# A change to a kernel

A Trainium2 kernel in raw Bass. Each change is traced through the code before it is run; then its result is given, and at the end why.

## The inputs

The reference program's inputs, by name, type and shape:

~~~text
L0_attn_x: float32 [16, 512, 128]
L0_attn_basis: float32 [128, 128]
L0_attn_q_coeffs: float32 [32, 128]
L0_attn_k_coeffs: float32 [32, 128]
L0_attn_v_coeffs: float32 [32, 128]
L0_attn_o_coeffs: float32 [32, 128]
L0_attn_decay_logit: float32 []
L0_attn_out_scale: float32 []
L0_ffn_router_w: float32 [128, 4]
L0_ffn_router_b: float32 [4]
L0_ffn_load_balancer: float32 [4]
L0_ffn_sw_w1: float32 [128, 512]
L0_ffn_sw_w3: float32 [128, 512]
L0_ffn_sw_w2: float32 [512, 128]
L0_ffn_me_eq_w: float32 [128, 128]
L0_ffn_me_eq_b: float32 [128]
L0_ffn_me_wv: float32 [128, 128]
L0_ffn_me_bv: float32 [128]
L0_ffn_me_wo: float32 [128, 128]
L0_ffn_me_bo: float32 [128]
L0_ffn_me_c1w: float32 [128, 256]
L0_ffn_me_c1b: float32 [256]
L0_ffn_me_c2w: float32 [256, 128]
L0_ffn_me_c2b: float32 [128]
L0_ffn_ce_syn_w: float32 [128, 128]
L0_ffn_ce_syn_b: float32 [128]
L0_ffn_ce_wv: float32 [128, 128]
L0_ffn_ce_bv: float32 [128]
L0_ffn_ce_wo: float32 [128, 128]
L0_ffn_ce_bo: float32 [128]
L0_ffn_ce_n1g: float32 [128]
L0_ffn_ce_n1b: float32 [128]
L0_ffn_ce_f1w: float32 [128, 256]
L0_ffn_ce_f1b: float32 [256]
L0_ffn_ce_f2w: float32 [256, 128]
L0_ffn_ce_f2b: float32 [128]
L0_ffn_ce_n2g: float32 [128]
L0_ffn_ce_n2b: float32 [128]
L0_ffn_ce_gen_w: float32 [128, 128]
L0_ffn_ce_gen_b: float32 [128]
L0_ffn_ml_w1: float32 [128, 512]
L0_ffn_ml_b1: float32 [512]
L0_ffn_ml_w2: float32 [512, 128]
L0_ffn_ml_b2: float32 [128]
~~~

## The kernel

This version passes the check below. Parts that the changes do not touch are left out, as marked.

~~~python
from contextlib import ExitStack
import concourse.bass as bass
from concourse import mybir
F32 = mybir.dt.float32
F32R = mybir.dt.float32r
I32 = mybir.dt.int32
ALU = mybir.AluOpType
ACT = mybir.ActivationFunctionType
AX = mybir.AxisListType
P = 128
GROUPS = 16
T = 512
NT = T // P
PAIRS = GROUPS // 2
C = 32
E = 4
I = 512
EPS = 1e-5
DMA_INC = 16
LOADS = [
    [("ce_x0", P + 1), ("ce_wv", P), ("ce_wo", P)],
    [("basisT", P), ("qkT", 4 * C), ("vcT", C), ("ocT", C), ("router", E)],
# ... lines 23 to 27 left out
COL, LOAD_OF, SPAN = {}, {}, []
# ... lines 29 to 36 left out
WCOLS = _at
VECS = ["me_bv", "me_bo", "me_c1b0", "me_c1b1", "ce_bv", "ce_bo", "n1g", "n1b", "f1b0", "f1b1", "f2b",
        "n2g", "n2b", "ml_b10", "ml_b11", "ml_b12", "ml_b13", "ml_b2"]
ROWS = {"gen_b": (0, P), "router_b": (P, E), "balancer": (P + E, E), "decay_logit": (P + 2 * E, 1),
        "out_scale": (P + 2 * E + 1, 1), "me_c2b": (P + 2 * E + 2, P)}
RCOLS = 2 * (P + E + 1)
# ... lines 43 to 46 left out
SCOLS = _at
WEIGHT_SPLITS = [(SPLIT["w1"], "sw_w1", 2 * I), (SPLIT["ml"], "ml_w1", I + 2 * P), (SPLIT["f2"], "f2w", 2 * P + I)]
FIRST_SPLITS = 2
EX_BANK = {3: 0, 0: 1, 2: 1, 1: 0}
LOGW = P + E
TOKW = LOGW + 2 * C
B = 32
BEHIND = NT - 1
SWAPS = P // B
ZEROTH = BEHIND * P - 1
DIAGONALS = ZEROTH + 1 + 2 * P
UNITS = ["tok0", "tok1", "tok2", "tok3", "a0", "b0", "c0", "c1", "c2", "c3", "st", "sc",
         "a1", "b1", "f1_0", "f1_1", "a2", "b2", "a3", "b3", "e3", "f2", "m0", "m1"]
NU = len(UNITS)
BANKS = 4
assert 2 * NU % BANKS == 0
class Group:
    def __init__(self, pair, off):
        self.pair, self.off = pair, off
        self.par = off % 2
    def next(self):
        return Group(self.pair, self.off + 1)
    def prev(self):
        return Group(self.pair, self.off - 1)
    def count(self, per, n):
        return self.pair * (2 * per) + (self.off * per + n)
    def half(self, per, n):
        return self.pair * per + (self.off // 2 * per + n)
    def index(self):
        return self.pair * 2 + self.off
    def bank(self, unit):
        return (NU * self.off + UNITS.index(unit)) % BANKS
    def uses_before(self, unit):
        return self.pair * (2 * NU // BANKS) + (NU * self.off + UNITS.index(unit)) // BANKS
def two_more(g):
    return not (isinstance(g.pair, int) and g.pair == PAIRS - 1)
def wait(eng, sem, value):
    if not isinstance(value, int) or value > 0:
        eng.wait_ge(sem, value)
def build(nc: bass.Bass, x: bass.AP, weights: bass.AP, vecs: bass.AP, rows: bass.AP, out: bass.AP):
    with ExitStack() as ctx:
        def sb(name, shape, dt=F32):
            return ctx.enter_context(nc.sbuf_tensor(name, shape, dt))
        def sem(name):
            return ctx.enter_context(nc.semaphore(name))
        W = sb("W", [P, WCOLS])
        VEC = sb("VEC", [P, len(VECS)])
        ROW = sb("ROW", [P, RCOLS])
        WH = sb("WH", [P, SCOLS], F32R)
        WL = sb("WL", [P, SCOLS], F32R)
        TH = sb("TH", [P, TOKW], F32R)
        TL = sb("TL", [P, TOKW], F32R)
# ... lines 99 to 104 left out
        earlier = sb("earlier", [P, E, E])
# ... lines 106 to 115 left out
        X = [sb(f"X{k}", [P, NT, P]) for k in range(2)]
        OUT = [sb(f"OUT{k}", [P, NT, P]) for k in range(2)]
# ... lines 118 to 128 left out
        Q = sb("Q", [3 * C, T], F32R)
        K = sb("K", [3 * C, T], F32R)
# ... lines 131 to 138 left out
        e3b = sb("e3b", [P, NT, P])
        e3t = sb("e3t", [P, NT, P])
        ub = sb("ub", [P, NT, P])
        ut = sb("ut", [P, NT, P])
        bias1, bias2 = (sb(name, [P, NT, P]) for name in ("bias1", "bias2"))
        h2 = sb("h2", [P, T])
        h2h = sb("h2h", [P, T], F32R)
        h2l = sb("h2l", [P, T], F32R)
# ... lines 147 to 149 left out
        negmean = {k: sb(f"negmean_{k}", [P, NT]) for k in "xc"}
        veps = {k: sb(f"veps_{k}", [P, NT]) for k in "xcu"}
        rstd = {k: sb(f"rstd_{k}", [P, NT]) for k in "xcu"}
        more = sb("more", [P, NT, E, E])
        lean = sb("lean", [P, NT, E])
        tlean = sb("tlean", [P, NT, E])
        half = sb("half", [P, NT, E])
        coef = [sb(f"coef{k}", [P, NT, E]) for k in range(2)]
# ... lines 158 to 162 left out
        gen_s = sb("gen_s", [P, P])
        bcast = sb("bcast", [P, 3, P])
        pr = sb("pr", [P, NT, P])
        gate = sb("gate", [P, 4, T])
        S = [ctx.enter_context(nc.psum_tensor(f"S{b}", [P, T], F32)) for b in range(BANKS)]
        TR = ctx.enter_context(nc.psum_tensor("TR", [P, T], F32))
        EX = [ctx.enter_context(nc.psum_tensor(f"EX{b}", [P, NT, P], F32)) for b in range(2)]
        ATT = ctx.enter_context(nc.psum_tensor("ATT", [P, NT, P], F32))
        LAST1 = [EX[EX_BANK[0]][:, 0, :], EX[EX_BANK[3]][:, 0, :], ATT[:, 0, :], S[0][:, 0:P]]
        qk_bank = ATT[:, :, :].rearrange("p t n -> p (t n)")
        turning = [nc.dram_tensor(f"turning{n}", (P, NT, P), F32, kind="Internal").ap() for n in range(3)]
# ... lines 174 to 201 left out
        e3_kept = sem("e3_kept")
# ... lines 203 to 222 left out
        lean_ready = sem("lean_ready")
        tlean_ready = sem("tlean_ready")
# ... lines 225 to 228 left out
        hid_low = sem("hid_low")
        u_stats = sem("u_stats")
        u_rstd = sem("u_rstd")
        ex_ready = [sem(f"ex_ready{e}") for e in range(E)]
        ex_taken = [sem(f"ex_taken{e}") for e in range(E)]
        biases_added = sem("biases_added")
        route_step = sem("route_step")
        hid3_high = sem("hid3_high")
        hid3_low = sem("hid3_low")
        e3_swapped = sem("e3_swapped")
        u_kept = sem("u_kept")
        u_swapped = sem("u_swapped")
        u_whole = sem("u_whole")
        u_scaled = sem("u_scaled")
        u_turned = sem("u_turned")
        u_read = sem("u_read")
        last_tile = sem("last_tile")
# ... lines 246 to 248 left out
        def w(name, first=0, width=None):
            at, full = COL[name]
            return W[:, at + first:at + first + (full if width is None else width)]
        def vec(name):
            n = VECS.index(name)
            return VEC[:, n:n + 1]
        def row(name):
            at, width = ROWS[name]
            return ROW[:, at:at + width]
        ALL = [S[0], S[1], S[2], S[3], EX[0], EX[1], ATT]
        flat = [b[:, :] if len(b.shape) == 2 else b[:, :, :].rearrange("p t n -> p (t n)") for b in ALL]
        FIRST = ["ce1", "oT", "qkv", "ce", "ce_b"]
        MM = FIRST + ["me1", "gen", "me2", "gen_b", "me", "me_b"]
        TAKEN = [name for name in MM if name not in ("ce1", "oT")]
        SETUP_EX = {"me1": 1, "gen": 0, "me2": 1, "gen_b": 0, "me": 1, "me_b": 1}
        bank_of = [n % len(ALL) if n < len(FIRST) else ALL.index(EX[SETUP_EX[MM[n]]]) for n in range(len(MM))]
        def prod(name, rows_=P, cols=P):
            if name == "me_b":
                return flat[bank_of[MM.index("me")]][:, 2 * P:2 * P + 2]
            return flat[bank_of[MM.index(name)]][0:rows_, 0:cols]
        block = ctx.enter_context(nc.Block())
        def turns(eng, turn, tail):
            turn(Group(0, 0), True, False)
            turn(Group(0, 1), False, False)
            with eng.Fori(1, PAIRS - 1) as i:
                turn(Group(i, 0), False, False)
                turn(Group(i, 1), False, False)
            turn(Group(PAIRS - 1, 0), False, False)
            turn(Group(PAIRS - 1, 1), False, True)
            tail(Group(PAIRS - 1, 1))
        @block.sync
        def _(sp):
            def load_x(g):
                sp.dma_start(X[g.par][:, :, :], x[g.index()].rearrange("(t p) h -> p t h", p=P)) \
                    .then_inc(x_loaded[g.par], DMA_INC)
            load_x(Group(0, 0))
            for n, (a, b) in enumerate(SPAN):
                sp.dma_start(W[:, a:b], weights[:, a:b]).then_inc(w_loaded[n], DMA_INC)
            load_x(Group(0, 1))
            for name in ("gen_b", "me_c2b"):
                at, width = ROWS[name]
                sp.dma_start(row(name), rows[0:1, at:at + width].broadcast_to([P, width])) \
                    .then_inc(bias_rows_loaded, DMA_INC)
            sp.wait_ge(decay_step, DECAY_STEPS)
            diagonals = falling[:, :]
            source, start = diagonals.tensor, diagonals.offset + ZEROTH
# ... lines 295 to 298 left out
            for n in range(BEHIND):
                sp.dma_start(reach[n * C:(n + 1) * C, :], bass.AP(source, start - (P - 1) - n * P,
                                                                  [diagonals.ap[0], [0, C], [1, BEHIND * P]])) \
                    .then_inc(mask_loaded, DMA_INC)
            def swap_back(dst, way, done):
                for j in range(SWAPS):
                    sp.dma_start(dst[j * B:(j + 1) * B, :, :].rearrange("p t (i q) -> p t i q", q=B),
                                 bass.AP(way.tensor, way.offset + j * B, [[T, B], [P, NT], [B * T, P // B], [1, B]])) \
                        .then_inc(done, DMA_INC)
            def swap_x(g):
                sp.wait_ge(x_normed, g.count(NT, NT))
                sp.dma_start(turning[0], xn[:, :, :]).then_inc(x_kept, DMA_INC)
                sp.wait_ge(x_kept, g.prev().count(DMA_INC, DMA_INC))
                swap_back(xb, turning[0], x_swapped)
            def swap_e3_and_u(g):
                b = g.bank("e3")
                sp.wait_ge(released[b], g.uses_before("e3") + 1)
                sp.dma_start(turning[1], e3T[:, :, :]).then_inc(e3_kept, DMA_INC)
                b = g.bank("f2")
                sp.wait_ge(released[b], g.uses_before("f2") + 1)
                sp.dma_start(turning[2], u[:, :].rearrange("p (t n) -> p t n", t=NT)).then_inc(u_kept, DMA_INC)
                sp.wait_ge(u_kept, g.count(DMA_INC, DMA_INC))
                swap_back(ub, turning[2], u_swapped)
                sp.wait_ge(e3_kept, g.count(DMA_INC, DMA_INC))
                swap_back(e3b, turning[1], e3_swapped)
            def store(g):
                sp.wait_ge(ex_taken[3], g.count(1, 1))
                sp.dma_start(out[g.index()].rearrange("(t p) h -> p t h", p=P), OUT[g.par][:, :, :]) \
                    .then_inc(out_stored[g.par], DMA_INC)
            def turn(g, first, last):
                if not first:
                    swap_e3_and_u(g.prev())
                if not last:
                    swap_x(g.next())
                if two_more(g):
                    sp.wait_ge(att_added, g.count(1, 1))
                    load_x(Group(g.pair, g.off + 2))
                if not first:
                    store(g.prev())
            def last_store(g):
                half = NT // 2
                for n in range(2):
                    sp.wait_ge(last_mixed, (n + 1) * half)
                    sp.dma_start(out[g.index()].rearrange("(t p) h -> p t h", p=P)[:, n * half:(n + 1) * half, :],
                                 OUT[g.par][:, n * half:(n + 1) * half, :]).then_inc(out_stored[g.par], DMA_INC)
            turns(sp, turn, last_store)
            for k in range(2):
                sp.wait_ge(out_stored[k], DMA_INC * (PAIRS + k))
        @block.gpsimd
        def _(pool):
            steps = [0]
            def const(ins):
                steps[0] += 1
                ins.then_inc(pool_const, 1)
                pool.wait_ge(pool_const, steps[0])
# ... lines 354 to 364 left out
            def root(k):
                pool.tensor_tensor(veps[k][:, :], mv[k][:, :, 1], eps4[:, :], ALU.add)
                pool.tensor_tensor(negmean[k][:, :], mv[k][:, :, 0], minus1[:, :], ALU.mult)
                pool.drain()
                return pool.tensor_tensor(rstd[k][:, :], veps[k][:, :], nhalf[:, :], ALU.pow)
            def norm(k, src, dst, done):
                root(k)
                pool.drain()
                for t in range(NT):
                    pool.tensor_scalar(dst[:, t, :], src[:, t, 0:P], negmean[k][:, t:t + 1], rstd[k][:, t:t + 1],
                                       ALU.add, ALU.mult).then_inc(done, 1)
            def norm_x(g):
                pool.wait_ge(x_stats, g.count(1, 1))
                norm("x", X[g.par], xn, x_normed)
            pool.wait_ge(x_stats, 1)
            root("x").then_inc(first_root, 1)
            def low_weights(splits):
                for n in splits:
                    first_col, name, width = WEIGHT_SPLITS[n]
                    pool.wait_ge(split_high, n + 1)
                    src = w(name, 0, width)
                    cols = slice(first_col, first_col + width)
                    pool.tensor_tensor(WL[:, cols], src, WH[:, cols], ALU.subtract).then_inc(split_low, 1)
            pool.wait_ge(x_normed, NT)
            low_weights(range(FIRST_SPLITS))
            def turn(g, first, last):
                pool.wait_ge(c_stats, g.count(1, 1))
                norm("c", pl, n1, c_normed)
                if first:
                    low_weights(range(FIRST_SPLITS, len(WEIGHT_SPLITS)))
                    norm_x(g.next())
                if not first:
                    root_u(g.prev())
                for j in range(4):
                    pool.wait_ge(hid3_high, g.count(4, j + 1))
                    pool.tensor_tensor(hid3l[:, j, :], hid[3][:, j, :], hid3h[:, j, :], ALU.subtract) \
                        .then_inc(hid3_low, 1)
                pool.wait_ge(hid_high, g.count(1, 1))
                for j in range(2):
                    pool.tensor_tensor(hidl[:, j, :], hid[2][:, j, :], hidh[:, j, :], ALU.subtract) \
                        .then_inc(hid_low, 1)
                add_biases(g, first)
                if two_more(g):
                    norm_x(Group(g.pair, g.off + 2))
            def add_biases(g, first):
                if first:
                    pool.wait_ge(bias_rows_loaded, 2 * DMA_INC)
                    pool.wait_ge(setup_took, TAKEN.index("gen_b") + 1)
                pool.wait_ge(att_added, g.count(1, 1))
                pool.wait_ge(route_step, g.count(ROUTE_STEPS, ROUTE_STEPS))
                wide = [P, NT, P]
                pool.tensor_tensor(bias1[:, :, :], row("me_c2b").unsqueeze(1).broadcast_to(wide),
                                   coef[g.par][:, :, 1:2].broadcast_to(wide), ALU.mult)
                pool.tensor_tensor(bias2[:, :, :], gen_bias[:, :].unsqueeze(1).broadcast_to(wide),
                                   coef[g.par][:, :, 2:3].broadcast_to(wide), ALU.mult)
                pool.drain()
                pool.tensor_tensor(bias1[:, :, :], bias1[:, :, :], bias2[:, :, :], ALU.add)
                pool.drain()
                ins = pool.tensor_tensor(OUT[g.par][:, :, :], OUT[g.par][:, :, :], bias1[:, :, :], ALU.add)
                ins.then_inc(biases_added, 1)
            def root_u(g):
                pool.wait_ge(u_stats, g.count(1, 1))
                pool.tensor_tensor(veps["u"][:, :], mv["u"][:, :, 1], eps4[:, :], ALU.add)
                pool.drain()
                pool.tensor_tensor(rstd["u"][:, :], veps["u"][:, :], nhalf[:, :], ALU.pow).then_inc(u_rstd, 1)
            turns(pool, turn, root_u)
        @block.scalar
        def _(act):
            small = slice(P, P + 2 * E + 2)
            act.dma_start(ROW[:, small], rows[0:1, small].broadcast_to([P, 2 * E + 2])).then_inc(row_loaded, DMA_INC)
            act.dma_start(VEC[:, :], vecs).then_inc(vec_loaded, DMA_INC)
            act.wait_ge(row_loaded, DMA_INC)
            act.activation(table_pick[:, :], row("decay_logit"), ACT.Gelu)
            act.activation(decay[:, :], row("decay_logit"), ACT.Tanh, scale=0.5).then_inc(decay_tanh, 1)
            def take_x(g):
                act.wait_ge(x_turned, g.count(1, 1))
                act.copy(xh[g.par][:, :], TR[:, :]).then_inc(x_high, 1)
            def high_weights(n):
                first_col, name, width = WEIGHT_SPLITS[n]
                act.wait_ge(w_loaded[LOAD_OF[name]], DMA_INC)
                src = w(name, 0, width)
                act.copy(WH[:, first_col:first_col + width], src).then_inc(split_high, 1)
# ... lines 447 to 476 left out
            def turn(g, first, last):
                def unit(name):
                    act.wait_ge(unit_ready, g.count(NU, UNITS.index(name) + 1))
                    return S[g.bank(name)], released[g.bank(name)]
                def half_gate(j):
                    a, _ = unit(f"a{j}")
                    act.activation(th[:, j, :], a[:, :], ACT.Tanh, scale=0.5).then_inc(th_ready, 1)
# ... lines 484 to 520 left out
                act.wait_ge(released[g.bank("f1_1")], g.uses_before("f1_1") + 1)
                act.copy(hidh[:, :, :], hid[2][:, :, :]).then_inc(hid_high, 1)
                half_gate(2)
                act.wait_ge(lean_ready, g.count(1, 1))
                act.activation(tlean[:, :, :], lean[:, :, :], ACT.Tanh).then_inc(tlean_ready, 1)
                half_gate(3)
                if not last:
                    take_x(g.next())
                wait(act, ex_ready[3], g.count(1, 0))
                e3, free = unit("e3")
                act.activation(e3T[:, :, :].rearrange("p t n -> p (t n)"), e3[:, :], ACT.Identity, bias=vec("ml_b2")).then_inc(free, 1)
                for j in range(2):
                    m, free = unit(f"m{j}")
                    act.activation(hid[1][:, j, :], m[:, :], ACT.Gelu, bias=me_b[:, j:j + 1]).then_inc(free, 1)
            turns(act, turn, lambda g: None)
        @block.vector
        def _(dve):
            chain = [0]
            def link(ins):
                chain[0] += 1
                ins.then_inc(setup_dve, 1)
                dve.wait_ge(setup_dve, chain[0])
            def x_moments(g):
                dve.wait_ge(x_loaded[g.par], g.half(DMA_INC, DMA_INC))
                for t in range(NT):
                    dve.bn_stats(stats["x"][:, t, :], X[g.par][:, t, :])
                dve.drain()
                for t in range(NT):
                    ins = dve.bn_aggr(mv["x"][:, t, :], stats["x"][:, t, :])
                ins.then_inc(x_stats, 1)
            step = [0]
            def decay_link(ins):
                step[0] += 1
                ins.then_inc(decay_step, 1)
                dve.wait_ge(decay_step, step[0])
# ... lines 556 to 570 left out
            def product(name):
                assert TAKEN[taken[0]] == name
                dve.wait_ge(setup_mm, MM.index(name) + 1)
                taken[0] += 1
            def took(ins):
                ins.then_inc(setup_took, 1)
                dve.wait_ge(setup_took, taken[0])
# ... lines 578 to 595 left out
            def x_low(g):
                dve.wait_ge(x_high, g.count(1, 1))
                dve.tensor_tensor(xl[g.par][:, :], TR[:, :], xh[g.par][:, :], ALU.subtract).then_inc(x_split, 1)
# ... lines 599 to 602 left out
            def found_rest(g):
                dve.wait_ge(found_taken, g.count(1, 1))
                dve.tensor_tensor(foundl[:, :], ATT[:, 0, :], foundh[:, :], ALU.subtract).then_inc(found_low, 1)
            def fold_first():
                dve.wait_ge(w_loaded[LOAD_OF["me_x0"]], DMA_INC)
                product("me1")
                dve.tensor_scalar(me_x1[:, P:P + 1], prod("me1", cols=P + 1)[:, P:P + 1], vec("me_bv"), None, ALU.add)
                took(dve.tensor_copy(me_x1[:, 0:P], prod("me1")))
                product("gen")
                took(dve.tensor_copy(gen_c[:, :], prod("gen")))
            def fold_second():
                product("me2")
                dve.tensor_scalar(me_x2[:, P:P + 1], prod("me2", cols=P + 1)[:, P:P + 1], vec("me_bo"), None, ALU.add)
                took(dve.tensor_copy(me_x2[:, 0:P], prod("me2")))
                product("gen_b")
                dve.wait_ge(bias_rows_loaded, 2 * DMA_INC)
                took(dve.tensor_tensor(gen_bias[:, :], prod("gen_b"), row("gen_b"), ALU.add))
            def fold_last():
                me = slice(SPLIT["me"], SPLIT["me"] + 2 * P)
                product("me")
                dve.wait_ge(setup_mm, len(MM))
                link(dve.tensor_copy(WH[:, me], prod("me", cols=2 * P)))
                took(dve.tensor_tensor(WL[:, me], prod("me", cols=2 * P), WH[:, me], ALU.subtract))
                product("me_b")
                took(dve.tensor_tensor(me_b[:, :], prod("me_b", cols=2),
                                       VEC[:, VECS.index("me_c1b0"):VECS.index("me_c1b0") + 2], ALU.add))
            def mix(g, e, added, count=None, src=None):
                dve.wait_ge(ex_ready[e], g.count(1, 1))
                dve.wait_ge(added, g.count(1, 1) if count is None else count)
                for t in range(NT):
                    ins = dve.scalar_tensor_tensor(out=OUT[g.par][:, t, :], in0=(src or EX[EX_BANK[e]])[:, t, :],
                                                   scalar=coef[g.par][:, t, e:e + 1], in1=OUT[g.par][:, t, :],
                                                   op0=ALU.mult, op1=ALU.add)
                ins.then_inc(ex_taken[e], 1)
            def expert2_coefs(g):
                dve.wait_ge(u_rstd, g.count(1, 1))
                dve.tensor_tensor(coef_r[:, :], coef[g.par][:, :, 2], rstd["u"][:, :], ALU.mult).then_inc(u_scaled, 1)
            def expert2(g):
                dve.wait_ge(u_scaled, g.count(1, 1))
                dve.wait_ge(ex_ready[2], g.count(1, 1))
                dve.wait_ge(ex_taken[1], g.count(1, 1))
                for t in range(NT):
                    ins = dve.scalar_tensor_tensor(out=OUT[g.par][:, t, :], in0=EX[EX_BANK[2]][:, t, :],
                                                   scalar=coef_r[:, t:t + 1], in1=OUT[g.par][:, t, :],
                                                   op0=ALU.mult, op1=ALU.add)
                ins.then_inc(ex_taken[2], 1)
            def expert0(g):
                mix(g, 0, biases_added)
            def expert1(g):
                mix(g, 1, ex_taken[0])
            def u_turn(g):
                dve.wait_ge(u_swapped, g.count(SWAPS * DMA_INC, SWAPS * DMA_INC))
                dve.transpose(ut[:, :, :].rearrange("p t n -> p (t n)"), ub[:, :, :].rearrange("p t n -> p (t n)")) \
                    .then_inc(u_whole, 1)
            def u_moments(g):
                dve.wait_ge(u_whole, g.count(1, 1))
                for t in range(NT):
                    dve.bn_stats(stats["u"][:, t, :], ut[:, t, :])
            def last_u_moments():
                dve.wait_ge(u_turned, 1)
                for t in range(NT):
                    ins = dve.bn_stats(stats["u"][:, t, :], ATT[:, t, :])
                ins.then_inc(u_read, 1)
            def u_combine(g):
                dve.drain()
                for t in range(NT):
                    ins = dve.bn_aggr(mv["u"][:, t, :], stats["u"][:, t, :])
                ins.then_inc(u_stats, 1)
            def turn_next(g):
                dve.wait_ge(route_step, g.count(ROUTE_STEPS, ROUTE_STEPS - 1))
                dve.wait_ge(h2_ready, g.count(1, 1))
                dve.wait_ge(x_swapped, g.count(SWAPS * DMA_INC, SWAPS * DMA_INC))
                dve.transpose(TR[:, :], xb[:, :, :].rearrange("p t n -> p (t n)")).then_inc(x_turned, 1)
            def turn(g, first, last):
                def unit(name):
                    dve.wait_ge(unit_ready, g.count(NU, UNITS.index(name) + 1))
                    return S[g.bank(name)], released[g.bank(name)]
                def masked_scores():
                    sc, free = unit("sc")
                    dve.tensor_tensor(pr[:, :, :], sc[:, :].rearrange("p (s t) -> p s t", s=NT),
                                      mask[:, :].unsqueeze(1).broadcast_to([P, NT, P]), ALU.mult).then_inc(free, 1)
                def silu(j):
                    dve.wait_ge(th_ready, g.count(4, j + 1))
                    a, a_free = S[g.bank(f"a{j}")], released[g.bank(f"a{j}")]
                    dve.scalar_tensor_tensor(out=gate[:, j, :], in0=th[:, j, :], scalar=1.0, in1=a[:, :],
                                             op0=ALU.add, op1=ALU.mult).then_inc(a_free, 1)
                    b, b_free = unit(f"b{j}")
                    dve.wait_ge(a_free, g.uses_before(f"a{j}") + 1)
                    dve.tensor_tensor(hid[0][:, j, :], gate[:, j, :], b[:, :], ALU.mult).then_inc(b_free, 1)
                rs = [0]
                def route(ins):
                    rs[0] += 1
                    ins.then_inc(route_step, 1)
                    dve.wait_ge(route_step, g.count(ROUTE_STEPS, rs[0]))
                logit = pl[:, :, P:P + E]
                same = TR[:, 0:NT * E * E].rearrange("p (t e f) -> p t e f", t=NT, e=E)
                again, rank, top = (TR[:, (E + n) * NT * E:(E + n + 1) * NT * E].rearrange("p (t e) -> p t e", t=NT)
                                    for n in range(3))
                topsum = TR[:, (E + 3) * NT * E:(E + 3) * NT * E + NT]
                mine = again.unsqueeze(3).broadcast_to([P, NT, E, E])
                other = logit.unsqueeze(2).broadcast_to([P, NT, E, E])
                for t in range(NT):
                    dve.wait_ge(kv_taken, g.count(NT, t + 1))
# ... lines 706 to 715 left out
                dve.wait_ge(qk_high, g.count(2, 1))
                dve.tensor_tensor(Q[C:2 * C, :], qk_bank[C:2 * C, :], Q[C:2 * C, :], ALU.subtract)
                silu(0)
                if not first:
                    u_turn(g.prev())
                dve.wait_ge(qk_high, g.count(2, 2))
                dve.tensor_tensor(K[2 * C:3 * C, :], qk_bank[3 * C:4 * C, :], K[C:2 * C, :], ALU.subtract) \
                    .then_inc(qk_split, 1)
                if not first:
                    u_moments(g.prev())
                    u_combine(g.prev())
                if first:
                    x_moments(g.next())
                if first:
# ... lines 730 to 741 left out
                silu(1)
                if not first:
                    expert1(g.prev())
                    expert2_coefs(g.prev())
                if first:
                    found_rest(g)
                route(dve.tensor_copy(again, logit))
                route(dve.tensor_tensor(same, other, mine, ALU.is_equal))
                route(dve.tensor_tensor(same, same,
                                        earlier[:, :, :].unsqueeze(1).broadcast_to([P, NT, E, E]), ALU.mult))
                route(dve.tensor_tensor(more[:, :, :, :], other, mine, ALU.is_gt))
                route(dve.tensor_tensor(same, more[:, :, :, :], same, ALU.add))
                if not first:
                    found_rest(g)
                route(dve.tensor_reduce(rank, same, AX.X, ALU.add))
                route(dve.scalar_tensor_tensor(out=top, in0=rank, scalar=1.5, in1=logit,
                                               op0=ALU.is_lt, op1=ALU.mult))
                route(dve.tensor_reduce(topsum, top, AX.X, ALU.add))
                dve.scalar_tensor_tensor(out=lean[:, :, :], in0=topsum.unsqueeze(2).broadcast_to([P, NT, E]),
                                         scalar=-0.5, in1=logit, op0=ALU.mult, op1=ALU.add).then_inc(lean_ready, 1)
                route(dve.tensor_scalar(half[:, :, :], rank, 1.5, 0.5, ALU.is_lt, ALU.mult))
                if not first:
                    expert2(g.prev())
                wait(dve, out_stored[g.par], g.half(DMA_INC, 0))
                dve.wait_ge(att_ready, g.count(1, 1))
                dve.tensor_tensor(OUT[g.par][:, :, :], ATT[:, :, :], X[g.par][:, :, :], ALU.add) \
# ... lines 768 to 771 left out
                silu(3)
                if not first and not last:
                    turn_next(g)
                if not first:
                    wait(dve, ex_taken[3], g.prev().count(1, 0))
                    dve.wait_ge(e3_swapped, g.prev().count(SWAPS * DMA_INC, SWAPS * DMA_INC))
                    dve.transpose(e3t[:, :, :].rearrange("p t n -> p (t n)"), e3b[:, :, :].rearrange("p t n -> p (t n)")) \
                        .then_inc(ex_ready[3], 1)
                if first:
                    turn_next(g)
                if not first:
                    mix(g.prev(), 3, ex_taken[2], src=e3t)
                dve.wait_ge(tlean_ready, g.count(1, 1))
                route(dve.scalar_tensor_tensor(out=coef[g.par][:, :, :], in0=tlean[:, :, :], scalar=1.0,
                                               in1=half[:, :, :], op0=ALU.add, op1=ALU.mult))
                f2, free = unit("f2")
                dve.scalar_tensor_tensor(out=u[:, :], in0=f2[:, :], scalar=vec("f2b"), in1=h2[:, :],
                                         op0=ALU.add, op1=ALU.add).then_inc(free, 1)
                if not last:
                    x_low(g.next())
# ... lines 792 to 796 left out
            def tail(g):
                last_u_moments()
                u_combine(g)
                def zero(t):
                    dve.wait_ge(last_zero, t + 1)
                    dve.scalar_tensor_tensor(out=OUT[g.par][:, t, :], in0=S[t][:, 0:P],
                                             scalar=coef[g.par][:, t, 0:1], in1=OUT[g.par][:, t, :],
                                             op0=ALU.mult, op1=ALU.add).then_inc(last_step, 1)
                dve.wait_ge(ex_taken[3], g.count(1, 1))
                zero(0)
                zero(1)
                dve.wait_ge(u_rstd, g.count(1, 1))
                dve.tensor_tensor(coef_r[:, :], coef[g.par][:, :, 2], rstd["u"][:, :], ALU.mult).then_inc(last_step, 1)
                dve.wait_ge(ex_ready[2], g.count(1, 1))
                dve.wait_ge(last_step, 3)
                for t in range(NT):
                    dve.scalar_tensor_tensor(out=OUT[g.par][:, t, :], in0=TR[:, t * P:(t + 1) * P],
                                             scalar=coef_r[:, t:t + 1], in1=OUT[g.par][:, t, :],
                                             op0=ALU.mult, op1=ALU.add).then_inc(last_step, 1)
                dve.wait_ge(last_step, 6)
                zero(2)
# ... lines 818 to 827 left out
        def _(pe):
            done = [0]
            def setup(name, n_out, lhsT, rhs=None, rows_=P):
                assert MM[done[0]] == name
                before = [n for n in range(done[0]) if bank_of[n] == bank_of[done[0]]]
                if before:
                    after(MM[before[-1]])
                pairs = ((lhsT, rhs),) if rhs is not None else lhsT
                for n, (a, b) in enumerate(pairs):
                    ins = pe.matmul(prod(name, rows_, n_out), a, b, start=(n == 0), stop=(n == len(pairs) - 1))
                ins.then_inc(setup_mm, 1)
                done[0] += 1
            def after(name):
                pe.wait_ge(setup_took, TAKEN.index(name) + 1)
# ... lines 842 to 851 left out
            def idle_products(count, cols):
                for _ in range(count):
                    pe.matmul(ATT[:, 0, :][:, 0:cols], ident[:, :], W[:, 0:cols], start=True, stop=True)
            def turn_x(g):
                for t in range(NT):
                    pe.wait_ge(x_normed, g.count(NT, t + 1))
                    ins = pe.transpose(TR[:, t * P:(t + 1) * P], xn[:, t, :], ident[:, :])
                ins.then_inc(x_turned, 1)
# ... lines 860 to 862 left out
            def fold_first():
                pe.wait_ge(w_loaded[LOAD_OF["me_x0"]], DMA_INC)
                setup("me1", P + 1, w("me_wv"), w("me_x0"))
                pe.wait_ge(setup_act, ACT_SETUP)
                setup("gen", P, center[:, :], gen_s[:, :])
            def fold_second():
                after("me1")
                setup("me2", P + 1, w("me_wo"), me_x1[:, :])
                setup("gen_b", P, bcast[:, 1, :], w("gen_w"))
            def fold_last():
                after("me2")
                setup("me", 2 * P, me_x2[:, 0:P], w("me_c1w"))
                for j in range(2):
                    ins = pe.matmul(prod("me_b")[:, j:j + 1], w("me_c1w", j * P, P),
                                    me_x2[:, P:P + 1], start=True, stop=True)
                ins.then_inc(setup_mm, 1)
            after("ce_b")
            def expert0(g):
                wait(pe, ex_taken[2], g.count(1, 0))
                b = g.bank("b3")
                pe.wait_ge(released[b], g.uses_before("b3") + 1)
                for t in range(NT):
                    for j in range(4):
                        ins = pe.matmul(EX[EX_BANK[0]][:, t, :], hid[0][:, j, t * P:(t + 1) * P],
                                        scaled[:, j * P:(j + 1) * P], start=(j == 0), stop=(j == 3))
                ins.then_inc(ex_ready[0], 1)
            def expert3(g):
                pe.wait_ge(ex_taken[1], g.prev().count(1, 1))
                b = g.bank("e3")
                pe.wait_ge(released[b], g.uses_before("e3") + 1)
                for t in range(NT):
                    ins = pe.transpose(EX[EX_BANK[3]][:, t, :], e3T[:, t, :], ident[:, :])
                ins.then_inc(ex_ready[3], 1)
            def expert1(g):
                wait(pe, ex_taken[1], g.count(1, 0))
                b = g.bank("m1")
                pe.wait_ge(released[b], g.uses_before("m1") + 1)
                for t in range(NT):
                    for j in range(2):
                        ins = pe.matmul(EX[EX_BANK[1]][:, t, :], hid[1][:, j, t * P:(t + 1) * P],
                                        w("me_c2w", j * P, P), start=(j == 0), stop=(j == 1))
                ins.then_inc(ex_ready[1], 1)
            def expert2(g):
                pe.wait_ge(ex_taken[0], g.count(1, 1))
                b = g.bank("f2")
                pe.wait_ge(released[b], g.uses_before("f2") + 1)
                for t in range(NT):
                    ins = pe.matmul(EX[EX_BANK[2]][:, t, :], u[:, t * P:(t + 1) * P], gen_c[:, :],
                                    start=True, stop=True)
                ins.then_inc(ex_ready[2], 1)
            def last_experts(g):
                expert3(g)
                pe.wait_ge(route_step, g.count(ROUTE_STEPS, ROUTE_STEPS - 1))
                for t in range(NT):
                    ins = pe.matmul(TR[:, t * P:(t + 1) * P], u[:, t * P:(t + 1) * P], gen_c[:, :],
                                    start=True, stop=True)
                ins.then_inc(ex_ready[2], 1)
                b = g.bank("b3")
                pe.wait_ge(released[b], g.uses_before("b3") + 1)
                for name in UNITS[-BANKS:]:
                    b = g.bank(name)
                    pe.wait_ge(released[b], g.uses_before(name) + 1)
                for t in range(NT):
                    for j in range(4):
                        ins = pe.matmul(S[t][:, 0:P], hid[0][:, j, t * P:(t + 1) * P],
                                        scaled[:, j * P:(j + 1) * P], start=(j == 0), stop=(j == 3))
                    ins.then_inc(last_zero, 1)
                for t in range(NT):
                    if t == 0:
                        pe.wait_ge(ex_taken[2], g.prev().count(1, 1))
                    elif t == 1:
                        pe.wait_ge(ex_taken[3], g.count(1, 1))
                    elif t == 2:
                        pe.wait_ge(u_read, 1)
                    else:
                        pe.wait_ge(last_step, 1)
                    for j in range(2):
                        ins = pe.matmul(LAST1[t], hid[1][:, j, t * P:(t + 1) * P],
                                        w("me_c2w", j * P, P), start=(j == 0), stop=(j == 1))
                    ins.then_inc(last_tile, 1)
            def turn(g, first, last):
                def fill(name):
                    wait(pe, released[g.bank(name)], g.uses_before(name))
                    return S[g.bank(name)]
                def three(name, col, hi, lo):
                    bank = fill(name)
                    wh, wl = WH[:, col:col + P], WL[:, col:col + P]
                    pe.matmul(bank[:, :], wh, hi, start=True, stop=False)
                    pe.matmul(bank[:, :], wh, lo, start=False, stop=False)
                    pe.matmul(bank[:, :], wl, hi, start=False, stop=True).then_inc(unit_ready, 1)
                h, l = xh[g.par][:, :], xl[g.par][:, :]
                def gates(j):
                    three(f"a{j}", SPLIT["w1"] + j * P, h, l)
                    three(f"b{j}", SPLIT["w3"] + j * P, h, l)
# ... lines 957 to 1064 left out
ROUTE_STEPS = 10
DECAY_STEPS = 10
DECAY_BEFORE_X = 8
IDLE_BEFORE = 5
IDLE_BEHIND = 3
POOL_CONSTS = 11
ACT_SETUP = 4
def kernel(**inputs):
# ... lines 1073 to 1076 left out
    def chunks(m):
        return np.concatenate([m[j * P:(j + 1) * P] for j in range(m.shape[0] // P)], axis=1)
# ... lines 1079 to 1109 left out
    args = [nc.dram_tensor(n, v.shape, mybir.dt.from_np(v.dtype), kind="ExternalInput").ap()
            for n, v in arrays.items()]
    out = nc.dram_tensor("out", (GROUPS, T, P), F32, kind="ExternalOutput").ap()
# ... lines 1113 to 1116 left out
~~~

## The check

Each version is built for the chip and then run in the instruction-level simulator with its race detector on. The run must end, and the outputs must be finite and agree with the reference within bounds. A version can fail by a data race, a semaphore race, a deadlock, NaN or inf, wrong values, a read of memory that it has not written, or a refusal by the build. The simulator fills memory that was never written with NaN and refuses most reads of bytes that still belong to an earlier tile.

## Change 1, to the kernel above

~~~diff
--- before.py
+++ after.py
@@ -140,7 +140,6 @@
         e3t = sb("e3t", [P, NT, P])
         ub = sb("ub", [P, NT, P])
         ut = sb("ut", [P, NT, P])
-        bias1, bias2 = (sb(name, [P, NT, P]) for name in ("bias1", "bias2"))
         h2 = sb("h2", [P, T])
         h2h = sb("h2h", [P, T], F32R)
         h2l = sb("h2l", [P, T], F32R)
@@ -150,7 +149,9 @@
         negmean = {k: sb(f"negmean_{k}", [P, NT]) for k in "xc"}
         veps = {k: sb(f"veps_{k}", [P, NT]) for k in "xcu"}
         rstd = {k: sb(f"rstd_{k}", [P, NT]) for k in "xcu"}
-        more = sb("more", [P, NT, E, E])
+        same, more = (sb(name, [P, NT, E, E]) for name in ("same", "more"))
+        again, rank, top = (sb(name, [P, NT, E]) for name in ("again", "rank", "top"))
+        topsum = sb("topsum", [P, NT])
         lean = sb("lean", [P, NT, E])
         tlean = sb("tlean", [P, NT, E])
         half = sb("half", [P, NT, E])
@@ -163,6 +164,7 @@
         gen_s = sb("gen_s", [P, P])
         bcast = sb("bcast", [P, 3, P])
         pr = sb("pr", [P, NT, P])
+        bias1, bias2 = (sb(name, [P, NT, P]) for name in ("bias1", "bias2"))
         gate = sb("gate", [P, 4, T])
         S = [ctx.enter_context(nc.psum_tensor(f"S{b}", [P, T], F32)) for b in range(BANKS)]
         TR = ctx.enter_context(nc.psum_tensor("TR", [P, T], F32))
@@ -229,6 +231,7 @@
         hid_low = sem("hid_low")
         u_stats = sem("u_stats")
         u_rstd = sem("u_rstd")
+        u_scaled = sem("u_scaled")
         ex_ready = [sem(f"ex_ready{e}") for e in range(E)]
         ex_taken = [sem(f"ex_taken{e}") for e in range(E)]
         biases_added = sem("biases_added")
@@ -239,7 +242,6 @@
         u_kept = sem("u_kept")
         u_swapped = sem("u_swapped")
         u_whole = sem("u_whole")
-        u_scaled = sem("u_scaled")
         u_turned = sem("u_turned")
         u_read = sem("u_read")
         last_tile = sem("last_tile")
@@ -317,10 +319,10 @@
                 b = g.bank("f2")
                 sp.wait_ge(released[b], g.uses_before("f2") + 1)
                 sp.dma_start(turning[2], u[:, :].rearrange("p (t n) -> p t n", t=NT)).then_inc(u_kept, DMA_INC)
+                sp.wait_ge(e3_kept, g.count(DMA_INC, DMA_INC))
+                swap_back(e3b, turning[1], e3_swapped)
                 sp.wait_ge(u_kept, g.count(DMA_INC, DMA_INC))
                 swap_back(ub, turning[2], u_swapped)
-                sp.wait_ge(e3_kept, g.count(DMA_INC, DMA_INC))
-                swap_back(e3b, turning[1], e3_swapped)
             def store(g):
                 sp.wait_ge(ex_taken[3], g.count(1, 1))
                 sp.dma_start(out[g.index()].rearrange("(t p) h -> p t h", p=P), OUT[g.par][:, :, :]) \
@@ -393,8 +395,6 @@
                 if first:
                     low_weights(range(FIRST_SPLITS, len(WEIGHT_SPLITS)))
                     norm_x(g.next())
-                if not first:
-                    root_u(g.prev())
                 for j in range(4):
                     pool.wait_ge(hid3_high, g.count(4, j + 1))
                     pool.tensor_tensor(hid3l[:, j, :], hid[3][:, j, :], hid3h[:, j, :], ALU.subtract) \
@@ -403,6 +403,8 @@
                 for j in range(2):
                     pool.tensor_tensor(hidl[:, j, :], hid[2][:, j, :], hidh[:, j, :], ALU.subtract) \
                         .then_inc(hid_low, 1)
+                if not first:
+                    root_u(g.prev())
                 add_biases(g, first)
                 if two_more(g):
                     norm_x(Group(g.pair, g.off + 2))
@@ -521,14 +523,14 @@
                 act.wait_ge(released[g.bank("f1_1")], g.uses_before("f1_1") + 1)
                 act.copy(hidh[:, :, :], hid[2][:, :, :]).then_inc(hid_high, 1)
                 half_gate(2)
-                act.wait_ge(lean_ready, g.count(1, 1))
-                act.activation(tlean[:, :, :], lean[:, :, :], ACT.Tanh).then_inc(tlean_ready, 1)
                 half_gate(3)
                 if not last:
                     take_x(g.next())
-                wait(act, ex_ready[3], g.count(1, 0))
+                wait(act, e3_kept, g.count(DMA_INC, 0))
                 e3, free = unit("e3")
                 act.activation(e3T[:, :, :].rearrange("p t n -> p (t n)"), e3[:, :], ACT.Identity, bias=vec("ml_b2")).then_inc(free, 1)
+                act.wait_ge(lean_ready, g.count(1, 1))
+                act.activation(tlean[:, :, :], lean[:, :, :], ACT.Tanh).then_inc(tlean_ready, 1)
                 for j in range(2):
                     m, free = unit(f"m{j}")
                     act.activation(hid[1][:, j, :], m[:, :], ACT.Gelu, bias=me_b[:, j:j + 1]).then_inc(free, 1)
@@ -634,10 +636,9 @@
                                                    scalar=coef[g.par][:, t, e:e + 1], in1=OUT[g.par][:, t, :],
                                                    op0=ALU.mult, op1=ALU.add)
                 ins.then_inc(ex_taken[e], 1)
-            def expert2_coefs(g):
+            def expert2(g):
                 dve.wait_ge(u_rstd, g.count(1, 1))
                 dve.tensor_tensor(coef_r[:, :], coef[g.par][:, :, 2], rstd["u"][:, :], ALU.mult).then_inc(u_scaled, 1)
-            def expert2(g):
                 dve.wait_ge(u_scaled, g.count(1, 1))
                 dve.wait_ge(ex_ready[2], g.count(1, 1))
                 dve.wait_ge(ex_taken[1], g.count(1, 1))
@@ -650,11 +651,10 @@
                 mix(g, 0, biases_added)
             def expert1(g):
                 mix(g, 1, ex_taken[0])
-            def u_turn(g):
+            def u_moments(g):
                 dve.wait_ge(u_swapped, g.count(SWAPS * DMA_INC, SWAPS * DMA_INC))
                 dve.transpose(ut[:, :, :].rearrange("p t n -> p (t n)"), ub[:, :, :].rearrange("p t n -> p (t n)")) \
                     .then_inc(u_whole, 1)
-            def u_moments(g):
                 dve.wait_ge(u_whole, g.count(1, 1))
                 for t in range(NT):
                     dve.bn_stats(stats["u"][:, t, :], ut[:, t, :])
@@ -669,7 +669,6 @@
                     ins = dve.bn_aggr(mv["u"][:, t, :], stats["u"][:, t, :])
                 ins.then_inc(u_stats, 1)
             def turn_next(g):
-                dve.wait_ge(route_step, g.count(ROUTE_STEPS, ROUTE_STEPS - 1))
                 dve.wait_ge(h2_ready, g.count(1, 1))
                 dve.wait_ge(x_swapped, g.count(SWAPS * DMA_INC, SWAPS * DMA_INC))
                 dve.transpose(TR[:, :], xb[:, :, :].rearrange("p t n -> p (t n)")).then_inc(x_turned, 1)
@@ -695,11 +694,7 @@
                     ins.then_inc(route_step, 1)
                     dve.wait_ge(route_step, g.count(ROUTE_STEPS, rs[0]))
                 logit = pl[:, :, P:P + E]
-                same = TR[:, 0:NT * E * E].rearrange("p (t e f) -> p t e f", t=NT, e=E)
-                again, rank, top = (TR[:, (E + n) * NT * E:(E + n + 1) * NT * E].rearrange("p (t e) -> p t e", t=NT)
-                                    for n in range(3))
-                topsum = TR[:, (E + 3) * NT * E:(E + 3) * NT * E + NT]
-                mine = again.unsqueeze(3).broadcast_to([P, NT, E, E])
+                mine = again[:, :, :].unsqueeze(3).broadcast_to([P, NT, E, E])
                 other = logit.unsqueeze(2).broadcast_to([P, NT, E, E])
                 for t in range(NT):
                     dve.wait_ge(kv_taken, g.count(NT, t + 1))
@@ -716,14 +711,9 @@
                 dve.wait_ge(qk_high, g.count(2, 1))
                 dve.tensor_tensor(Q[C:2 * C, :], qk_bank[C:2 * C, :], Q[C:2 * C, :], ALU.subtract)
                 silu(0)
-                if not first:
-                    u_turn(g.prev())
                 dve.wait_ge(qk_high, g.count(2, 2))
                 dve.tensor_tensor(K[2 * C:3 * C, :], qk_bank[3 * C:4 * C, :], K[C:2 * C, :], ALU.subtract) \
                     .then_inc(qk_split, 1)
-                if not first:
-                    u_moments(g.prev())
-                    u_combine(g.prev())
                 if first:
                     x_moments(g.next())
                 if first:
@@ -742,26 +732,12 @@
                 silu(1)
                 if not first:
                     expert1(g.prev())
-                    expert2_coefs(g.prev())
                 if first:
                     found_rest(g)
-                route(dve.tensor_copy(again, logit))
-                route(dve.tensor_tensor(same, other, mine, ALU.is_equal))
-                route(dve.tensor_tensor(same, same,
-                                        earlier[:, :, :].unsqueeze(1).broadcast_to([P, NT, E, E]), ALU.mult))
-                route(dve.tensor_tensor(more[:, :, :, :], other, mine, ALU.is_gt))
-                route(dve.tensor_tensor(same, more[:, :, :, :], same, ALU.add))
                 if not first:
                     found_rest(g)
-                route(dve.tensor_reduce(rank, same, AX.X, ALU.add))
-                route(dve.scalar_tensor_tensor(out=top, in0=rank, scalar=1.5, in1=logit,
-                                               op0=ALU.is_lt, op1=ALU.mult))
-                route(dve.tensor_reduce(topsum, top, AX.X, ALU.add))
-                dve.scalar_tensor_tensor(out=lean[:, :, :], in0=topsum.unsqueeze(2).broadcast_to([P, NT, E]),
-                                         scalar=-0.5, in1=logit, op0=ALU.mult, op1=ALU.add).then_inc(lean_ready, 1)
-                route(dve.tensor_scalar(half[:, :, :], rank, 1.5, 0.5, ALU.is_lt, ALU.mult))
-                if not first:
-                    expert2(g.prev())
+                    u_moments(g.prev())
+                    u_combine(g.prev())
                 wait(dve, out_stored[g.par], g.half(DMA_INC, 0))
                 dve.wait_ge(att_ready, g.count(1, 1))
                 dve.tensor_tensor(OUT[g.par][:, :, :], ATT[:, :, :], X[g.par][:, :, :], ALU.add) \
@@ -772,18 +748,33 @@
                 silu(3)
                 if not first and not last:
                     turn_next(g)
+                route(dve.tensor_copy(again[:, :, :], logit))
+                route(dve.tensor_tensor(same[:, :, :, :], other, mine, ALU.is_equal))
+                route(dve.tensor_tensor(same[:, :, :, :], same[:, :, :, :],
+                                        earlier[:, :, :].unsqueeze(1).broadcast_to([P, NT, E, E]), ALU.mult))
+                route(dve.tensor_tensor(more[:, :, :, :], other, mine, ALU.is_gt))
+                route(dve.tensor_tensor(same[:, :, :, :], more[:, :, :, :], same[:, :, :, :], ALU.add))
+                route(dve.tensor_reduce(rank[:, :, :], same[:, :, :, :], AX.X, ALU.add))
+                route(dve.scalar_tensor_tensor(out=top[:, :, :], in0=rank[:, :, :], scalar=1.5, in1=logit,
+                                               op0=ALU.is_lt, op1=ALU.mult))
+                route(dve.tensor_reduce(topsum[:, :], top[:, :, :], AX.X, ALU.add))
+                dve.scalar_tensor_tensor(out=lean[:, :, :], in0=topsum[:, :].unsqueeze(2).broadcast_to([P, NT, E]),
+                                         scalar=-0.5, in1=logit, op0=ALU.mult, op1=ALU.add).then_inc(lean_ready, 1)
+                route(dve.tensor_scalar(half[:, :, :], rank[:, :, :], 1.5, 0.5, ALU.is_lt, ALU.mult))
+                if first:
+                    turn_next(g)
+                if not first:
+                    expert2(g.prev())
+                dve.wait_ge(tlean_ready, g.count(1, 1))
+                route(dve.scalar_tensor_tensor(out=coef[g.par][:, :, :], in0=tlean[:, :, :], scalar=1.0,
+                                               in1=half[:, :, :], op0=ALU.add, op1=ALU.mult))
                 if not first:
                     wait(dve, ex_taken[3], g.prev().count(1, 0))
                     dve.wait_ge(e3_swapped, g.prev().count(SWAPS * DMA_INC, SWAPS * DMA_INC))
                     dve.transpose(e3t[:, :, :].rearrange("p t n -> p (t n)"), e3b[:, :, :].rearrange("p t n -> p (t n)")) \
                         .then_inc(ex_ready[3], 1)
-                if first:
-                    turn_next(g)
                 if not first:
                     mix(g.prev(), 3, ex_taken[2], src=e3t)
-                dve.wait_ge(tlean_ready, g.count(1, 1))
-                route(dve.scalar_tensor_tensor(out=coef[g.par][:, :, :], in0=tlean[:, :, :], scalar=1.0,
-                                               in1=half[:, :, :], op0=ALU.add, op1=ALU.mult))
                 f2, free = unit("f2")
                 dve.scalar_tensor_tensor(out=u[:, :], in0=f2[:, :], scalar=vec("f2b"), in1=h2[:, :],
                                          op0=ALU.add, op1=ALU.add).then_inc(free, 1)
@@ -912,7 +903,6 @@
                 ins.then_inc(ex_ready[2], 1)
             def last_experts(g):
                 expert3(g)
-                pe.wait_ge(route_step, g.count(ROUTE_STEPS, ROUTE_STEPS - 1))
                 for t in range(NT):
                     ins = pe.matmul(TR[:, t * P:(t + 1) * P], u[:, t * P:(t + 1) * P], gen_c[:, :],
                                     start=True, stop=True)
~~~

### Trace

1. Hunks, in order.
 - `bias1, bias2` move in the allocation order.
 - `same, again, rank, top, topsum` become SBUF tensors instead of slices of PSUM `TR`.
 - `u_scaled` is created elsewhere in the list.
 - SP does the `e3b` swap before the `ub` swap.
 - Pool runs `root_u(g.prev())` after `hidl`.
 - ACT guards `e3T` with `e3_kept`, and runs `tlean` after `e3`.
 - `expert2_coefs` is folded into `expert2`, and `u_turn` into `u_moments`.
 - `turn_next` loses a `route_step` wait.
 - DVE moves `u_moments`/`u_combine` after `found_rest`, the routing after `silu(3)`, `expert2` after the routing, and `coef` before the `e3t` transpose and mix.
 - PE `last_experts` loses a `route_step` wait.

2. New tensors. `same` takes 64 bytes more per partition than nothing, `again`, `rank` and `top` 64 each and `topsum` 16. `more` is `[P, 4, 4, 4]`, which is 256 bytes, so `same` is in fact 256 and not 64. The growth is 256 + 192 + 16 = 464 bytes per partition. The total cannot be formed, and the growth is small. `same` is written by `is_equal` before the multiply, `again` by `tensor_copy`, `rank` and `topsum` by the reduces, `top` by the scalar op. Each `route` waits on its own `route_step`, so every same-engine read follows a completed write, which the VectorE page demands. All SBUF inputs span the full 128 partitions from 0, so no quadrant mismatch arises.

3. Step numbers. The routed ops are copy 1, is_equal 2, mult 3, is_gt 4, add 5, rank 6, top 7, topsum 8, half 9, coef 10. `ROUTE_STEPS` = 10 still matches, and the count in each turn is unchanged.

4. SP swap order. For g-1 in turn g: `e3_kept` wait, `swap_back(e3b)`, `u_kept` wait, `swap_back(ub)`. Could `e3b` be overwritten while DVE still transposes g-2? `store(g-2)` at the end of SP turn g-1 waits `ex_taken[3]` for g-2, which follows that transpose through `ex_ready[3]`. The same wait covers `ub`, because mix 3 waits `ex_taken[2]`, which comes after `u_whole`. `turning[1]` and `turning[2]` are rewritten only after that store too.

5. ACT guard. `e3T` is written in turn g after `wait(act, e3_kept, g.count(DMA_INC, 0))`: group 0 gives 0 and is skipped, group 1 waits 16, group 15 waits 7·32+16 = 240. Exactly g DMAs precede it, and the DMA page makes the full increment mean that the data moved. The only other reader of `e3T`, PE's `expert3`, runs in the last group alone. Does SP issue that DMA in time? It waits only `released` for e3 of g-1, plus `store(g-2)`, both from earlier turns.

6. Deadlock over `tlean`. ACT now does `half_gate(3)`, `take_x`, `e3`, then `lean_ready`. DVE does `silu(3)`, `turn_next` (middle), routing, `lean`, `expert2(prev)`, then waits `tlean_ready`.
 - Middle turn: `take_x` needs `x_turned`, already issued by `turn_next`. `e3` needs PE's unit in bank 20 mod 4 = 0, whose earlier use a2 is released by `silu(2)`. That call lies in omitted lines, but before the printed `silu(3)`.
 - First turn: `turn_next` stands after `half` and before the `tlean` wait, so ACT passes `take_x`.
 - Last turn: no `take_x`, no `turn_next`.
 Nothing in the routing waits on ACT, so no printed cycle appears.

7. Deadlock over `expert2`. DVE waits `u_rstd` for g-1; Pool gives it after `hid3_high` and `hid_high` of g, and `u_stats`. ACT produces `hid_high` before `half_gate(2)`, and `silu(3)` on DVE already needed `half_gate(3)`, so the ACT half is past. `u_stats` comes from `u_combine`, earlier in DVE's queue. Pool's `add_biases(g)` comes after `root_u`, so its wait for route step 10 does not hold `u_rstd` back. If PE's omitted turn has `expert0(g)` ahead of `e3`, its `ex_taken[2]` wait for g-1 is met by `expert2`, which stands ahead of the `tlean` wait.

8. Statistics moved. `u_moments` waits `u_swapped` at 64 per group, transposes, waits `u_whole`, then `bn_stats`; `u_combine` drains and aggregates. `mv["u"]` is rewritten one turn later; Pool's read is finished by the `u_rstd` wait in `expert2`. In the tail, `u_combine` for group 15 follows `expert2` for group 14 on DVE. `rstd["u"]` and `coef_r` hold by the same chain: the next `root_u` needs a `u_stats` that DVE emits after its read.

9. `u` and PE. DVE rewrites `u` at f2 in turn g. SP's read of g-1 ended before `u_swapped`; PE's `expert2` read ended before `ex_ready[2]`, waited in DVE's `expert2`. Both precede f2.

10. `xn` and `xb`. Pool writes `xn` for g+2 after route step 10 of g, in `add_biases`. SP's DMA of `xn` for g+1 must be over. `turn_next(g)` waits `x_swapped`, and stands before coef on DVE both in the first turn and in middle turns, so step 10 still implies it. `xb` is rewritten by SP after `released` of f2 of g-1, which follows `turn_next(g-1)` on the FIFO engine.

11. `TR`. Its former routing use is gone. DVE writes it in `turn_next`, ACT reads after `x_turned`, DVE reads in `x_low` after `x_high`; between them no DVE op touches that bank. Before the next `turn_next`, `x_low` is earlier on DVE. Removing the step-9 wait there concerned DVE alone.

12. Removed PE wait. `last_experts` writes `TR` in group 15. In the printed lines the last reads of `TR` before that are `take_x` and `x_low` for group 15, in turn 14; DVE's coef and f2 of turn 15 stand behind them in its queue. Did the wait also protect `u`? Step 9 is `half`, while `u` is written after coef at f2, so that wait never covered `u`. The ordering for `u` must come from omitted PE tail code, where `u_turned` is produced; it is not shown. `expert3` waits `released` of e3, an ACT increment after `unit_ready` for e3 of group 15, and that unit needs group 15's `xl` consumers ahead of it on PE, so `TR` itself is free.

13. `lean`, `tlean`, `half`, `coef`. `lean` of g+1 follows the `tlean_ready` wait of g. ACT rewrites `tlean` only after `lean_ready` of g+1, issued after coef of g. Routing reads `pl` later than before, though still in DVE's own turn; the code that fills `pl` is omitted near the `kv_taken` loop. `coef[g.par]` differs in parity from that used by `expert2` and mix 3 of g-1.

14. OUT chain. The order `expert1`, `expert2`, mix 3 for g-1 is kept by `ex_taken` waits, now with the att add of g between them in the other OUT buffer. `store(g-1)` waits `ex_taken[3]`, later than before but in the same turn; the next add into that parity waits `out_stored`.

15. Weighing: no fault is found in the printed lines. The riskiest new access is PE's `TR` write in `last_experts`, closed for ACT's reads by `expert3` waiting `released` of e3, and for DVE's read in `x_low` by PE needing its result. Next is ACT's earlier `e3T` write, closed by the `e3_kept` wait. The omitted PE and ACT lines leave some doubt about a cycle. The forecast is that the version passes.

Verdict before the run: it passes the check (chance of passing: 87 in 100).

### Result

The version passed the check.

## Why change 1 passed

A near version deadlocked:

~~~text
DeadlockException: Deadlock detected!
simulate(): machine quiescent with 20 timeline(s) still parked — deadlock:
  core 0 I-1273: parked on SemWait { wait: SyncWait { sync_type: semaphore, id: 160, ant_name: Some("tlean_ready"), wait_mode: sem_ge_imm, wait_value: Some(1), wait_reg: None }, receive_overhead_ns: 7 }
  core 0 I-2348: parked on SemWait { wait: SyncWait { sync_type: semaphore, id: 140, ant_name: Some("x_split"), wait_mode: sem_ge_imm, wait_value: Some(2), wait_reg: None }, receive_overhead_ns: 12 }
[cut]
~~~

From that version to this one:

~~~diff
--- before.py
+++ after.py
@@ -527,5 +527,5 @@
                 if not last:
                     take_x(g.next())
-                wait(act, ex_ready[3], g.count(1, 0))
+                wait(act, e3_kept, g.count(DMA_INC, 0))
                 e3, free = unit("e3")
                 act.activation(e3T[:, :, :].rearrange("p t n -> p (t n)"), e3[:, :], ACT.Identity, bias=vec("ml_b2")).then_inc(free, 1)
@@ -762,4 +762,6 @@
                                          scalar=-0.5, in1=logit, op0=ALU.mult, op1=ALU.add).then_inc(lean_ready, 1)
                 route(dve.tensor_scalar(half[:, :, :], rank[:, :, :], 1.5, 0.5, ALU.is_lt, ALU.mult))
+                if first:
+                    turn_next(g)
                 if not first:
                     expert2(g.prev())
@@ -772,6 +774,4 @@
                     dve.transpose(e3t[:, :, :].rearrange("p t n -> p (t n)"), e3b[:, :, :].rearrange("p t n -> p (t n)")) \
                         .then_inc(ex_ready[3], 1)
-                if first:
-                    turn_next(g)
                 if not first:
                     mix(g.prev(), 3, ex_taken[2], src=e3t)
~~~

The easiest place to break was the order of `take_x(g.next())` and the tanh. ACT now runs `take_x`, then `e3`, and only then the activation that increments `tlean_ready`. Whatever ACT waits for there must stand ahead of DVE's `dve.wait_ge(tlean_ready, g.count(1, 1))`.

In group 0, `take_x` of group 1 needs `x_turned` at 2. Group 1's increment comes from `turn_next(g)`, which here stands after `half` and before the `tlean_ready` wait. The near version put it after that wait. ACT and DVE then wait on each other, which fits the message: one timeline parked on `tlean_ready` at 1, another on `x_split` at 2, likely PE wanting group 1's split. The message names no pair, so the cycle is read from the code.

The other differing line, ACT's guard, removes a like cycle from group 1 on. There `wait(act, ex_ready[3], g.count(1, 0))` needs the `e3t` transpose, which stands behind the same `tlean_ready` wait. `e3_kept` instead comes from SP's copy of `e3T`, which does not depend on that wait of the current group. That cycle by itself is not run. The kernel before the change ran the tanh ahead of `half_gate(3)` and `take_x`, so neither cycle could form. The rule comes from the code: each engine's queue stops at an unmet wait.

On a chip. No chip run of this version is shown, and a pass in the simulator leaves that open.

The trace in hindsight. Step 6 decided it: "`turn_next` stands after `half` and before the `tlean` wait, so ACT passes `take_x`."

Step 2 says "`same` takes 64 bytes more"; the value is 256, which the step itself then gives, and its sum of 464 is right. Step 5 says SP "waits only `released` for e3 of g-1, plus `store(g-2)`"; ahead of that copy SP also passes `x_normed`, `x_kept` and, where `two_more` holds for g-1, `att_added` in turn g-1. Its conclusion stands.

Steps 6, 7, 12 and 13 leaned on left-out lines: `silu(2)`, the producer of `hid3_high`, the ordering of `u` in the PE tail, and the filling of `pl`. The pass settles, for the simulator, the doubts about a cycle and about `TR` and `u` in the last group.

To carry over. When an activation is moved later in one engine's queue, list every wait now ahead of it, and check that the instruction meeting each one stands before the other engine's wait for that activation, in the first turn as well as in a middle one.
